# Reordering the last chunk's tail: all second-half compaction on the vector engine, accumulator uses numbered from the step list, one output store

A Trainium2 kernel in raw Bass, reviewed for correctness before it was run.

## The reference

~~~python
import numpy as np
import jax
import jax.numpy as jnp
def _softmax(x, axis=-1):
    return jax.nn.softmax(x, axis=axis)
def _gelu(x):
    return jax.nn.gelu(x, approximate=True)
def _silu(x):
    return jax.nn.silu(x)
def _sigmoid(x):
    return jax.nn.sigmoid(x)
def _layernorm(x, axis=-1, eps=1e-05):
    m = jnp.mean(x, axis=axis, keepdims=True)
    v = jnp.var(x, axis=axis, keepdims=True)
    return (x - m) / jnp.sqrt(v + eps)
def _scatter_add(tgt, idx, src, axis=0):
    return tgt.at[idx].add(src)
def _segment_sum(src, seg, n):
    return jax.ops.segment_sum(src, seg, n)
kernel_name = 'mk_dlrm_tower_d1_rec_r8_925983'
def setup_inputs(seed: int=0):
    np.random.seed(seed)
    _w = jnp.asarray
    def _rec_inputs():
        import jax
        import jax.numpy as jnp
        _tk = jax.random.key(seed)
        dense_ctx = jax.random.normal(jax.random.fold_in(_tk, 190), (512, 16), jnp.float32)
        ids = jnp.stack([jax.random.randint(jax.random.fold_in(_tk, 200 + f), (512,), 0, v, jnp.int32) for f, v in enumerate([12500, 125000, 12500, 1250, 1250, 1000, 1250, 1000, 1250, 1250, 1250, 12500, 12500, 12500, 12500, 1000, 1000, 1000, 1000, 1250, 1000, 12500, 1250, 1000, 1250, 1000, 1000])], axis=1)
        tbl_0 = 0.05 * jax.random.normal(jax.random.fold_in(_tk, 500 + 0), (12500, 128), jnp.float32)
        tbl_1 = 0.05 * jax.random.normal(jax.random.fold_in(_tk, 500 + 1), (125000, 128), jnp.float32)
        tbl_2 = 0.05 * jax.random.normal(jax.random.fold_in(_tk, 500 + 2), (12500, 128), jnp.float32)
        tbl_3 = 0.05 * jax.random.normal(jax.random.fold_in(_tk, 500 + 3), (1250, 128), jnp.float32)
        tbl_4 = 0.05 * jax.random.normal(jax.random.fold_in(_tk, 500 + 4), (1250, 128), jnp.float32)
        tbl_5 = 0.05 * jax.random.normal(jax.random.fold_in(_tk, 500 + 5), (1000, 128), jnp.float32)
        tbl_6 = 0.05 * jax.random.normal(jax.random.fold_in(_tk, 500 + 6), (1250, 128), jnp.float32)
        tbl_7 = 0.05 * jax.random.normal(jax.random.fold_in(_tk, 500 + 7), (1000, 128), jnp.float32)
        tbl_8 = 0.05 * jax.random.normal(jax.random.fold_in(_tk, 500 + 8), (1250, 128), jnp.float32)
        tbl_9 = 0.05 * jax.random.normal(jax.random.fold_in(_tk, 500 + 9), (1250, 128), jnp.float32)
        tbl_10 = 0.05 * jax.random.normal(jax.random.fold_in(_tk, 500 + 10), (1250, 128), jnp.float32)
        tbl_11 = 0.05 * jax.random.normal(jax.random.fold_in(_tk, 500 + 11), (12500, 128), jnp.float32)
        tbl_12 = 0.05 * jax.random.normal(jax.random.fold_in(_tk, 500 + 12), (12500, 128), jnp.float32)
        tbl_13 = 0.05 * jax.random.normal(jax.random.fold_in(_tk, 500 + 13), (12500, 128), jnp.float32)
        tbl_14 = 0.05 * jax.random.normal(jax.random.fold_in(_tk, 500 + 14), (12500, 128), jnp.float32)
        tbl_15 = 0.05 * jax.random.normal(jax.random.fold_in(_tk, 500 + 15), (1000, 128), jnp.float32)
        tbl_16 = 0.05 * jax.random.normal(jax.random.fold_in(_tk, 500 + 16), (1000, 128), jnp.float32)
        tbl_17 = 0.05 * jax.random.normal(jax.random.fold_in(_tk, 500 + 17), (1000, 128), jnp.float32)
        tbl_18 = 0.05 * jax.random.normal(jax.random.fold_in(_tk, 500 + 18), (1000, 128), jnp.float32)
        tbl_19 = 0.05 * jax.random.normal(jax.random.fold_in(_tk, 500 + 19), (1250, 128), jnp.float32)
        tbl_20 = 0.05 * jax.random.normal(jax.random.fold_in(_tk, 500 + 20), (1000, 128), jnp.float32)
        tbl_21 = 0.05 * jax.random.normal(jax.random.fold_in(_tk, 500 + 21), (12500, 128), jnp.float32)
        tbl_22 = 0.05 * jax.random.normal(jax.random.fold_in(_tk, 500 + 22), (1250, 128), jnp.float32)
        tbl_23 = 0.05 * jax.random.normal(jax.random.fold_in(_tk, 500 + 23), (1000, 128), jnp.float32)
        tbl_24 = 0.05 * jax.random.normal(jax.random.fold_in(_tk, 500 + 24), (1250, 128), jnp.float32)
        tbl_25 = 0.05 * jax.random.normal(jax.random.fold_in(_tk, 500 + 25), (1000, 128), jnp.float32)
        tbl_26 = 0.05 * jax.random.normal(jax.random.fold_in(_tk, 500 + 26), (1000, 128), jnp.float32)
        _rk = jax.random.fold_in(_tk, 7)
        W_top1 = 0.0521996 * jax.random.normal(jax.random.fold_in(_tk, 801), (367, 512), jnp.float32)
        W_top2 = 0.0441942 * jax.random.normal(jax.random.fold_in(_tk, 802), (512, 256), jnp.float32)
        W_top3 = 0.0625 * jax.random.normal(jax.random.fold_in(_tk, 803), (256, 1), jnp.float32)
        b_top1 = jnp.zeros((512,), jnp.float32)
        b_top2 = jnp.zeros((256,), jnp.float32)
        return (dense_ctx, ids, tbl_0, tbl_1, tbl_2, tbl_3, tbl_4, tbl_5, tbl_6, tbl_7, tbl_8, tbl_9, tbl_10, tbl_11, tbl_12, tbl_13, tbl_14, tbl_15, tbl_16, tbl_17, tbl_18, tbl_19, tbl_20, tbl_21, tbl_22, tbl_23, tbl_24, tbl_25, tbl_26, W_top1, b_top1, W_top2, b_top2, W_top3)
    dense_ctx, ids, tbl_0, tbl_1, tbl_2, tbl_3, tbl_4, tbl_5, tbl_6, tbl_7, tbl_8, tbl_9, tbl_10, tbl_11, tbl_12, tbl_13, tbl_14, tbl_15, tbl_16, tbl_17, tbl_18, tbl_19, tbl_20, tbl_21, tbl_22, tbl_23, tbl_24, tbl_25, tbl_26, W_top1, b_top1, W_top2, b_top2, W_top3 = _rec_inputs()
    def _L0_rec_setup():
        import jax, jax.numpy as jnp
        import numpy as np
        def _tri_indices(num_feas):
            return np.array([i * num_feas + j for j in range(1, num_feas) for i in range(j)], dtype=np.int32)
        key = jax.random.key(seed)
        batch, num_feas, embed_dim = (2048, 27, 128)
        inputs = jax.random.normal(key, (batch, num_feas, embed_dim), dtype=jnp.float32)
        return {'inputs': inputs, 'num_feas': num_feas}
    _L0_rec_all = _L0_rec_setup()
    _L0_rec_in = {k: v for k, v in _L0_rec_all.items() if k in ()}
    del _L0_rec_all
    return {'dense_ctx': dense_ctx, 'ids': ids, 'tbl_0': tbl_0, 'tbl_1': tbl_1, 'tbl_2': tbl_2, 'tbl_3': tbl_3, 'tbl_4': tbl_4, 'tbl_5': tbl_5, 'tbl_6': tbl_6, 'tbl_7': tbl_7, 'tbl_8': tbl_8, 'tbl_9': tbl_9, 'tbl_10': tbl_10, 'tbl_11': tbl_11, 'tbl_12': tbl_12, 'tbl_13': tbl_13, 'tbl_14': tbl_14, 'tbl_15': tbl_15, 'tbl_16': tbl_16, 'tbl_17': tbl_17, 'tbl_18': tbl_18, 'tbl_19': tbl_19, 'tbl_20': tbl_20, 'tbl_21': tbl_21, 'tbl_22': tbl_22, 'tbl_23': tbl_23, 'tbl_24': tbl_24, 'tbl_25': tbl_25, 'tbl_26': tbl_26, 'W_top1': W_top1, 'b_top1': b_top1, 'W_top2': W_top2, 'b_top2': b_top2, 'W_top3': W_top3}
def reference(dense_ctx, ids, tbl_0, tbl_1, tbl_2, tbl_3, tbl_4, tbl_5, tbl_6, tbl_7, tbl_8, tbl_9, tbl_10, tbl_11, tbl_12, tbl_13, tbl_14, tbl_15, tbl_16, tbl_17, tbl_18, tbl_19, tbl_20, tbl_21, tbl_22, tbl_23, tbl_24, tbl_25, tbl_26, W_top1, b_top1, W_top2, b_top2, W_top3):
    import jax
    import jax.numpy as jnp
    def _L0_rec_ref(inputs, num_feas):
        import jax, jax.numpy as jnp
        import numpy as np
        def _tri_indices(num_feas):
            return np.array([i * num_feas + j for j in range(1, num_feas) for i in range(j)], dtype=np.int32)
        dot = jnp.einsum('bnd,bmd->bnm', inputs, inputs)
        idx = jnp.asarray(_tri_indices(num_feas))
        flat = dot.reshape(inputs.shape[0], num_feas * num_feas)
        return flat[:, idx]
    e = jnp.stack([tbl_0[ids[:, 0]], tbl_1[ids[:, 1]], tbl_2[ids[:, 2]], tbl_3[ids[:, 3]], tbl_4[ids[:, 4]], tbl_5[ids[:, 5]], tbl_6[ids[:, 6]], tbl_7[ids[:, 7]], tbl_8[ids[:, 8]], tbl_9[ids[:, 9]], tbl_10[ids[:, 10]], tbl_11[ids[:, 11]], tbl_12[ids[:, 12]], tbl_13[ids[:, 13]], tbl_14[ids[:, 14]], tbl_15[ids[:, 15]], tbl_16[ids[:, 16]], tbl_17[ids[:, 17]], tbl_18[ids[:, 18]], tbl_19[ids[:, 19]], tbl_20[ids[:, 20]], tbl_21[ids[:, 21]], tbl_22[ids[:, 22]], tbl_23[ids[:, 23]], tbl_24[ids[:, 24]], tbl_25[ids[:, 25]], tbl_26[ids[:, 26]]], axis=1)
    z = _L0_rec_ref(e, 27)
    z = z.reshape(z.shape[0], -1)
    h = jnp.concatenate([z, dense_ctx], axis=1)
    h = jnp.maximum(h @ W_top1 + b_top1, 0.0)
    h = jnp.maximum(h @ W_top2 + b_top2, 0.0)
    y = h @ W_top3
    return y
_drawn_inputs = setup_inputs
def setup_inputs(seed=0):
    import zlib
    import numpy as np
    out = dict(_drawn_inputs(seed))
    spreads = {'b_top1': (0.0, 0.1), 'b_top2': (0.0, 0.1)}
    factors = {}
    for name, (base, spread) in spreads.items():
        noise = np.random.default_rng([zlib.crc32(name.encode()), seed]).standard_normal(out[name].shape)
        drawn = base * np.exp(spread * noise) if base else spread * noise
        out[name] = jnp.asarray(drawn.astype(out[name].dtype))
    for name, factor in factors.items():
        out[name] = (out[name] * factor).astype(out[name].dtype)
    return out
~~~

## The kernel before

This version passed the check below.

~~~python
from collections import namedtuple
from contextlib import ExitStack
import numpy as np
import concourse.bass as bass
from concourse import mybir
F32 = mybir.dt.float32
F16 = mybir.dt.float16
BF16 = mybir.dt.bfloat16
F32R = mybir.dt.float32r
U32 = mybir.dt.uint32
ALU = mybir.AluOpType
ACT = mybir.ActivationFunctionType
P = 128
Q = 32
NQ = P // Q
BANK = 512
ONE_HOT_VOCAB = 1000
F16_EXACT = 2048.0
MAX_ONE_HOT = 10
VP = 125
VQ = ONE_HOT_VOCAB // VP
TR = 3
ACT_FIRST = 7
PR = 3
ER = 3
IW = 2
HS = VQ // IW
WARM = (20, 9, 12)
PART_FROM = 2
SHARES = (0.6, 0.6)
IR = 3
FULL_DMA = VP // 16 * 16
Part = namedtuple("Part", "rows dve_blocks act_blocks tiles")
def pair_blocks(nf, spare):
    blocks, j = [], 1
    while j < nf:
        rows = min(2, nf - j)
        if rows + 1 <= nf - j and spare - 3 >= (nf - j - 3 + 1) // 2:
            rows = 3
        spare -= rows * (rows - 1) // 2
        blocks.append((j, j + rows, j + rows - 1))
        j += rows
    assert spare >= 0
    return blocks
def runs(features):
    out = []
    for i, f in enumerate(features):
        if out and out[-1][1] + out[-1][2] == f:
            out[-1][2] += 1
        else:
            out.append([i, f, 1])
    return out
def build(nc, dense_ctx, ids, tables, w_top1, b_top1, w_top2, b_top2, w_top3, consts, y):
    B, NF = ids.shape
    D = tables[0].shape[1]
    ND = dense_ctx.shape[1]
    N1, N2 = w_top1.shape[1], w_top2.shape[1]
    M1, M2 = N1 // P, N2 // P
    CH = B // P
    assert D == P and NF <= Q
    one_hot = [f for f in range(NF) if tables[f].shape[0] == ONE_HOT_VOCAB][-MAX_ONE_HOT:]
    part_n = len(one_hot) - 1
    NO = len(one_hot)
    look_from = [0] * part_n + [PART_FROM * P]
    gathered = [f for f in range(NF) if f not in one_hot] + [one_hot[part_n]]
    NG = len(gathered)
    batches = [[gathered[i:i + BANK // P] for i in range(0, NG, BANK // P)] for c in range(CH)]
    for c in range(PART_FROM, CH):
        del batches[c][-1][-1]
    NB = len(batches[0])
    assert all(all(b) for b in batches)
    pairs = NF * (NF - 1) // 2
    KT = -(-(pairs + ND) // P)
    blocks = pair_blocks(NF, KT * P - pairs - ND)
    starts = [sum((j1 - j0) * w for j0, j1, w in blocks[:n]) for n in range(len(blocks) + 1)]
    K1 = starts[-1] + ND
    tiles = [(g * P, min((g + 1) * P, K1)) for g in range(KT)]
    spb = Q // 2
    assert spb * NF <= BANK and KT * P <= BANK and len(tiles) == KT
    with ExitStack() as ctx:
        def sb(name, shape, dt=F32):
            return ctx.enter_context(nc.sbuf_tensor(name, shape, dt))
        def psum(name, shape):
            return ctx.enter_context(nc.psum_tensor(name, shape, F32))
        def sem(name):
            return ctx.enter_context(nc.semaphore(name))
        cst = sb("cst", [P, P + VQ])
        ident, row_no = cst[:, 0:P], cst[:, P:P + VQ]
        ids_sb = sb("ids_sb", [P, CH, NF], ids.dtype)
        ids_f = sb("ids_f", [P, CH, NF])
        ids_t = sb("ids_t", [NF, B], F16)
        ident16 = sb("ident16", [NF, NF], F16)
        warm = sb("warm", [P, P], BF16)
        emb = sb("emb", [P, ER, NG, D])
        emb_t = sb("emb_t", [P, B, NF])
        table = sb("table", [P, TR, VQ, D])
        hi = sb("hi", [P, PR, VQ, D], F32R)
        lo = sb("lo", [P, PR, VQ, D], F32R)
        id_row = sb("id_row", [P, IR, IW, B])
        hot = sb("hot", [P, 2, VQ, B], F32R)
        z = sb("z", [P, 2, NF, Q])
        zc = sb("zc", [P, CH, KT * P])
        zt = sb("zt", [P, KT, B])
        w1 = sb("w1", [P, KT, N1])
        w2 = sb("w2", [P, M1, N2])
        w3 = sb("w3", [P, M2])
        b1 = sb("b1", [P, M1])
        b2 = sb("b2", [P, M2])
        h1 = sb("h1", [P, M1, B])
        h2 = sb("h2", [P, M2, B])
        y_row = sb("y_row", [1, B])
        ps_emb = psum("ps_emb", [P, 2, BANK])
        ps_gram = psum("ps_gram", [P, 2, BANK])
        ps_z = psum("ps_z", [P, BANK])
        ps_bc = psum("ps_bc", [P, BANK])
        ps_acc = psum("ps_acc", [P, 2, BANK])
        ids_in = sem("ids_in")
        cst_in = sem("cst_in")
        dense_in = sem("dense_in")
        w_in = sem("w_in")
        table_in = [sem(f"table_in{n}") for n in range(NO)]
        rows_in = [[sem(f"rows_in{c}_{i}") for i in range(NB)] for c in range(CH)]
        y_out = sem("y_out")
        w1_zero = sem("w1_zero")
        init_done = sem("init_done")
        ids_f_ready = sem("ids_f_ready")
        ids_t_done = sem("ids_t_done")
        ids_t_ready = sem("ids_t_ready")
        bcast_done = sem("bcast_done")
        id_row_ready = sem("id_row_ready")
        hi_ready = sem("hi_ready")
        lo_ready = sem("lo_ready")
        hot_ready = sem("hot_ready")
        hot_used = sem("hot_used")
        acc_done = sem("acc_done")
        acc_read = sem("acc_read")
        emb_tr = sem("emb_tr")
        emb_read = [sem("emb_read_dve"), sem("emb_read_act")]
        gram_done = sem("gram_done")
        z_ready = sem("z_ready")
        zc_dve = sem("zc_dve")
        zc_act = sem("zc_act")
        zt_done = sem("zt_done")
        zt_ready = sem("zt_ready")
        ranges = [(c * P, (c + 1) * P) for c in range(CH)]
        USES = M1 + M2 + 1
        edge = sum(at < P for at in starts[:-1])
        def part(a, b, share, of_tiles):
            own = a + round((b - a) * share)
            return Part((blocks[a][0], blocks[b - 1][1]), range(a, own), range(own, b), of_tiles)
        whole = [part(0, len(blocks), 2 / 3, range(KT))]
        halves = [part(0, edge, SHARES[0], range(0, 1)), part(edge, len(blocks), SHARES[1], range(1, KT))]
        parts = [halves if c == CH - 1 else whole for c in range(CH)]
        w1_rows = []
        for at, (j0, j1, w) in zip(starts, blocks):
            w1_rows += [(at + (j - j0) * w, j * (j - 1) // 2, j) for j in range(j0, j1)]
        w1_rows.append((starts[-1], pairs, ND))
        w1_rows = [(max(at, a), first + max(at, a) - at, min(at + n, b) - max(at, a))
                   for at, first, n in w1_rows for a, b in tiles if at < b and at + n > a]
        steps = []
        units, all_tiles = range(M1), range(KT)
        def prepare(n, what):
            if n < NO:
                steps.append((what, n))
        def turns(n):
            for _ in range(n):
                t = sum(s[0] == "turn" for s in steps)
                steps.append(("turn", t // NB, t % NB))
        steps += [("parts", 0), ("ids", 0), ("hot", 0), ("ids", 1), ("parts", 1), ("hot", 1)]
        for n in range(NO):
            prepare(n + 2, "parts")
            steps.append(("look", n))
            prepare(n + 2, "ids")
            prepare(n + 2, "hot")
            if n >= 2:
                turns(1)
        turns(2 * NB - (NO - 2))
        steps += [("gram", 0), ("products", 0, 0), ("compact", 0, 0)]
        turns(2)
        steps += [("gram", 1), ("zt", 0, 0), ("products", 1, 0)]
        turns(1)
        steps += [("first", 0, units, all_tiles), ("compact", 1, 0), ("second", 0, 0), ("second", 0, 1), ("zt", 1, 0),
                  ("last", 0), ("first", 1, units, all_tiles)]
        turns(2)
        steps += [("second", 1, 0), ("gram", 2), ("products", 2, 0), ("second", 1, 1), ("compact", 2, 0)]
        turns(1)
        steps += [("last", 1), ("zt", 2, 0)]
        turns(2)
        steps += [("first", 2, units, all_tiles)]
        turns(2)
        steps += [("gram", 3), ("products", 3, 0), ("products", 3, 1), ("compact", 3, 0), ("second", 2, 0),
                  ("second", 2, 1), ("zt", 3, 0), ("first", 3, units[:2], all_tiles[:1]), ("compact", 3, 1),
                  ("last", 2), ("zt", 3, 1), ("first", 3, units[2:], all_tiles[:1]),
                  ("first", 3, units, all_tiles[1:]), ("second", 3, 0), ("second", 3, 1), ("last", 3)]
        assert steps.count(("turn", CH - 1, NB - 1)) == 1
        def copier(t):
            return 1 if t < ACT_FIRST or t % 2 else 0
        def copies(t, who):
            return sum(copier(x) == who for x in range(t))
        weight_count = 16 * (len(w1_rows) + 4)
        block = ctx.enter_context(nc.Block())
        @block.sync
        def _(sp):
            sp.dma_start(ids_sb[:], ids.rearrange("(c p) f -> p c f", p=P)).then_inc(ids_in, 16)
            for n, f in enumerate(one_hot):
                if n >= TR:
                    sp.wait_ge(lo_ready, n - TR + 1)
                src = tables[f].rearrange("(p q) d -> p q d", q=VQ)
                for a, b in ((0, FULL_DMA), (FULL_DMA, VP)):
                    sp.dma_start(table[a:b, n % TR], src[a:b]).then_inc(table_in[n], 16)
            sp.dma_start(zc[:, :, starts[-1]:K1], dense_ctx.rearrange("(c p) e -> p c e", p=P)
                         ).then_inc(dense_in, 16)
            with nc.allow_non_contiguous_dma(reason="biases and last weights, one value per partition"):
                sp.dma_start(b1[:], b_top1.rearrange("(m p) -> p m", p=P)).then_inc(w_in, 16)
                sp.dma_start(b2[:], b_top2.rearrange("(m p) -> p m", p=P)).then_inc(w_in, 16)
                sp.dma_start(w3[:], w_top3.rearrange("(m p) o -> p (m o)", p=P)).then_inc(w_in, 16)
            sp.dma_start(w2[:], w_top2.rearrange("(m p) n -> p m n", p=P)).then_inc(w_in, 16)
            sp.wait_ge(w1_zero, 1)
            for at, first, n in w1_rows:
                g, p0 = at // P, at % P
                sp.dma_start(w1[p0:p0 + n, g, :], w_top1[first:first + n, :]).then_inc(w_in, 16)
            for r, (b0, bn) in enumerate(ranges):
                sp.wait_ge(acc_read, NO + USES * (r + 1))
                sp.dma_start(y[b0:bn, :].rearrange("b o -> o b"), y_row[0:1, b0:bn]).then_inc(y_out, 16)
            sp.wait_ge(y_out, 16 * len(ranges))
        @block.gpsimd
        def _(pool):
            pool.memset(w1[:], 0.0).then_inc(w1_zero, 1)
            pool.wait_ge(ids_in, 16)
            for c in range(CH):
                for i, batch in enumerate(batches[c]):
                    if c >= ER:
                        pool.wait_ge(emb_tr, (c - ER) * NB + i + 1)
                    for s, f in enumerate(batch):
                        index = ids_sb[:, c, f:f + 1].bitcast(U32)
                        pool.indirect_dma_start(emb[:, c % ER, i * (BANK // P) + s, :], None, tables[f],
                                                bass.IndirectOffsetOnAxis(ap=index, axis=0)
                                                ).then_inc(rows_in[c][i], 16)
        def emb_t_copy(eng_copy, c, i):
            src = ps_emb[:, (c * NB + i) % 2, :].rearrange("p (f b) -> p b f", b=P)
            for at, f, n in runs(batches[c][i]):
                last = eng_copy(emb_t[:, c * P:(c + 1) * P, f:f + n], src[:, :, at:at + n])
            return last
        def compact(eng_copy, c, n):
            j0, j1, w = blocks[n]
            return eng_copy(zc[:, c, starts[n]:starts[n + 1]].rearrange("p (j i) -> p j i", i=w), z[:, c % 2, j0:j1, 0:w])
        def first_sum(r, m):
            n = ranges[r][1] - ranges[r][0]
            if r < len(ranges) - 1:
                return ps_acc[:, (NO + USES * r + m) % 2, 0:n]
            return (ps_emb, ps_gram)[m // 2][:, m % 2, 0:n]
        @block.tensor
        def _(pe):
            def keep_warm(n):
                for _ in range(n):
                    pe.matmul(ps_emb[:, 0, 0:P], warm[:], warm[:], start=True, stop=True)
            def turn_ids():
                pe.wait_ge(cst_in, 16)
                pe.wait_ge(init_done, 2)
                pe.wait_ge(ids_f_ready, 1)
                for c in range(CH):
                    last = pe.transpose(ps_z[0:NF, c * P:(c + 1) * P], ids_f[:, c, :], ident)
                last.then_inc(ids_t_done, 1)
            def broadcast_ids(n):
                pe.wait_ge(ids_t_ready, 1)
                if n >= 2:
                    pe.wait_ge(id_row_ready, n - 1)
                f = one_hot[n]
                pe.matmul((ps_z, ps_bc)[n % 2][:, 0:B], ident16[:, f:f + 1].to_broadcast([NF, P]), ids_t[:, :],
                          start=True, stop=True).then_inc(bcast_done, 1)
            def look_up(n):
                b0 = look_from[n]
                if n == 0:
                    keep_warm(WARM[2])
                pe.wait_ge(lo_ready, n + 1)
                if n >= 2:
                    pe.wait_ge(acc_read, n - 1)
                for k in range(HS):
                    pe.wait_ge(hot_ready, HS * n + k + 1)
                    for q in range(IW * k, IW * (k + 1)):
                        for part in (hi, lo):
                            last = pe.matmul(ps_acc[:, n % 2, b0:B], part[0:VP, n % PR, q, :], hot[0:VP, n % 2, q, b0:B],
                                             start=(q == 0 and part is hi), stop=(q == VQ - 1 and part is lo))
                    if k < HS - 1:
                        last.then_inc(hot_used, 1)
                last.then_inc(acc_done, 1)
            def turn_rows(c, i):
                t = c * NB + i
                pe.wait_ge(cst_in, 16)
                pe.wait_ge(rows_in[c][i], 16 * len(batches[c][i]))
                if t >= 2:
                    pe.wait_ge(emb_read[copier(t - 2)], copies(t - 1, copier(t - 2)))
                for s in range(len(batches[c][i])):
                    last = pe.transpose(ps_emb[:, t % 2, s * P:(s + 1) * P], emb[:, c % ER, i * (BANK // P) + s, :], ident)
                last.then_inc(emb_tr, 1)
            def gram(c):
                if c == 0:
                    pe.wait_ge(init_done, 3)
                    pe.wait_ge(acc_read, NO)
                else:
                    pe.wait_ge(z_ready, c)
                for who in range(2):
                    if copies((c + 1) * NB, who):
                        pe.wait_ge(emb_read[who], copies((c + 1) * NB, who))
                for s in range(Q):
                    for k in range(NQ):
                        e = emb_t[:, c * P + k * Q + s, :]
                        out = ps_gram[k * Q:k * Q + NF, s // spb, s % spb * NF:(s % spb + 1) * NF]
                        last = pe.matmul(out, e, e, start=True, stop=True, tile_position=(0, k * Q))
                last.then_inc(gram_done, 1)
            def turn_products(c, i):
                pe.wait_ge(zc_dve, c + i + 1)
                pe.wait_ge(zc_act, c + i + 1)
                if c == 0:
                    pe.wait_ge(dense_in, 16)
                    pe.wait_ge(id_row_ready, NO)
                elif i == 0:
                    pe.wait_ge(zt_ready, KT * c)
                for g in parts[c][i].tiles:
                    a, b = tiles[g]
                    last = pe.transpose((ps_z, ps_bc)[i][0:b - a, g * P:(g + 1) * P], zc[:, c, a:b], ident)
                last.then_inc(zt_done, 1)
            def first_layer(r, of_units, of_tiles):
                b0, bn = ranges[r]
                u = NO + USES * r
                if r == 0:
                    pe.wait_ge(w_in, weight_count)
                for m in of_units:
                    for g in of_tiles:
                        if m == of_units[0]:
                            pe.wait_ge(zt_ready, KT * r + g + 1)
                        if g == 0 and r < len(ranges) - 1:
                            pe.wait_ge(acc_read, u + m - 1)
                        a, b = tiles[g]
                        last = pe.matmul(first_sum(r, m), w1[0:b - a, g, m * P:(m + 1) * P], zt[0:b - a, g, b0:bn],
                                         start=(g == 0), stop=(g == KT - 1))
                    if g == KT - 1:
                        last.then_inc(acc_done, 1)
            def second_layer(r, m2):
                b0, bn = ranges[r]
                n = bn - b0
                u = NO + USES * r + M1 + m2
                if r < len(ranges) - 1:
                    pe.wait_ge(acc_read, u - 1)
                for m in range(M1):
                    if m2 == 0:
                        pe.wait_ge(acc_read, NO + USES * r + m + 1)
                    last = pe.matmul(ps_acc[:, u % 2, 0:n], w2[:, m, m2 * P:(m2 + 1) * P], h1[:, m, b0:bn],
                                     start=(m == 0), stop=(m == M1 - 1))
                last.then_inc(acc_done, 1)
            def last_layer(r):
                b0, bn = ranges[r]
                n = bn - b0
                u = NO + USES * r + M1 + M2
                for m2 in range(M2):
                    pe.wait_ge(acc_read, NO + USES * r + M1 + m2 + 1)
                    last = pe.matmul(ps_acc[0:1, u % 2, 0:n], w3[:, m2:m2 + 1], h2[:, m2, b0:bn],
                                     start=(m2 == 0), stop=(m2 == M2 - 1))
                last.then_inc(acc_done, 1)
            pe.wait_ge(init_done, 1)
            keep_warm(WARM[0])
            turn_ids()
            keep_warm(WARM[1])
            take = {"ids": broadcast_ids, "look": look_up, "turn": turn_rows, "gram": gram, "zt": turn_products,
                    "first": first_layer, "second": second_layer, "last": last_layer}
            for what, *which in steps:
                if what in take:
                    take[what](*which)
        @block.vector
        def _(dve):
            def low_part(n):
                dve.wait_ge(hi_ready, n + 1)
                if n >= PR:
                    dve.wait_ge(acc_done, n - PR + 1)
                dve.tensor_tensor(lo[0:VP, n % PR], table[0:VP, n % TR], hi[0:VP, n % PR].bitcast(F32),
                                  ALU.subtract).then_inc(lo_ready, 1)
            def make_hot(n):
                b0 = look_from[n]
                dve.wait_ge(id_row_ready, n + 1)
                if n == 0:
                    dve.wait_ge(cst_in, 16)
                for k in range(HS):
                    if n >= 2:
                        if k < HS - 1:
                            dve.wait_ge(hot_used, (HS - 1) * (n - 2) + k + 1)
                        else:
                            dve.wait_ge(acc_done, n - 1)
                    dve.tensor_scalar(hot[0:VP, n % 2, IW * k:IW * (k + 1), b0:B], id_row[0:VP, n % IR, :, b0:B],
                                      row_no[0:VP, IW * k:IW * k + 1], None, ALU.is_equal).then_inc(hot_ready, 1)
            def copy_rows(c, i):
                t = c * NB + i
                if copier(t) == 0:
                    dve.wait_ge(emb_tr, t + 1)
                    emb_t_copy(dve.tensor_copy, c, i).then_inc(emb_read[0], 1)
            def products(c, i):
                j0, j1 = parts[c][i].rows
                if i == 0:
                    dve.wait_ge(gram_done, c + 1)
                    if c >= 2:
                        dve.wait_ge(zc_act, c - 1)
                src = ps_gram[:, :, 0:spb * NF].rearrange("p h (s j) -> p j h s", j=NF)
                dve.transpose(z[:, c % 2, j0:j1, :], src[:, j0:j1]).then_inc(z_ready, 1)
                dve.wait_ge(z_ready, c + i + 1)
                for n in parts[c][i].dve_blocks:
                    last = compact(dve.tensor_copy, c, n)
                last.then_inc(zc_dve, 1)
            def copy_zt(c, i):
                dve.wait_ge(zt_done, c + i + 1)
                for g in parts[c][i].tiles:
                    a, b = tiles[g]
                    dve.tensor_copy(zt[0:b - a, g, c * P:(c + 1) * P], (ps_z, ps_bc)[i][0:b - a, g * P:(g + 1) * P]
                                    ).then_inc(zt_ready, 1)
            dve.memset(warm[:], 0.0).then_inc(init_done, 1)
            dve.memset(ps_z[:], 0.0).then_inc(init_done, 1)
            dve.memset(ps_gram[:], 0.0).then_inc(init_done, 1)
            dve.wait_ge(ids_in, 16)
            dve.tensor_copy(ids_f[:], ids_sb[:]).then_inc(ids_f_ready, 1)
            dve.wait_ge(cst_in, 16)
            dve.tensor_copy(ident16[:], ident[0:NF, 0:NF])
            dve.wait_ge(ids_t_done, 1)
            dve.tensor_scalar(ids_t[:], ps_z[0:NF, 0:B], F16_EXACT, None, ALU.min).then_inc(ids_t_ready, 1)
            take = {"parts": low_part, "hot": make_hot, "turn": copy_rows, "products": products, "zt": copy_zt}
            for what, *which in steps:
                if what in take:
                    take[what](*which)
        @block.scalar
        def _(act):
            def copy(out, in_):
                return act.activation(out, in_, ACT.Copy)
            def high_part(n):
                act.wait_ge(table_in[n], 32)
                if n >= PR:
                    act.wait_ge(acc_done, n - PR + 1)
                copy(hi[0:VP, n % PR], table[0:VP, n % TR]).then_inc(hi_ready, 1)
            def copy_id_row(n):
                act.wait_ge(bcast_done, n + 1)
                if n >= IR:
                    act.wait_ge(hot_ready, HS * (n - IR + 1))
                for k in range(IW):
                    last = act.activation(id_row[:, n % IR, k, :], (ps_z, ps_bc)[n % 2][:, 0:B], ACT.Copy, bias=float(-k))
                last.then_inc(id_row_ready, 1)
            def looked_up(n):
                act.wait_ge(acc_done, n + 1)
                b0 = look_from[n]
                copy(emb_t[:, b0:B, one_hot[n]], ps_acc[:, n % 2, b0:B]).then_inc(acc_read, 1)
            def copy_rows(c, i):
                t = c * NB + i
                if copier(t) == 1:
                    act.wait_ge(emb_tr, t + 1)
                    emb_t_copy(copy, c, i).then_inc(emb_read[1], 1)
            def compact_products(c, i):
                act.wait_ge(z_ready, c + i + 1)
                for n in parts[c][i].act_blocks:
                    last = compact(copy, c, n)
                last.then_inc(zc_act, 1)
            def first_layer(r, of_units, of_tiles):
                b0, bn = ranges[r]
                u = NO + USES * r
                if KT - 1 not in of_tiles:
                    return
                if r == 0:
                    act.wait_ge(w_in, weight_count)
                for m in of_units:
                    act.wait_ge(acc_done, u + m + 1)
                    act.activation(h1[:, m, b0:bn], first_sum(r, m), ACT.Relu, bias=b1[:, m:m + 1]).then_inc(acc_read, 1)
            def second_layer(r, m2):
                b0, bn = ranges[r]
                n = bn - b0
                u = NO + USES * r + M1 + m2
                act.wait_ge(acc_done, u + 1)
                act.activation(h2[:, m2, b0:bn], ps_acc[:, u % 2, 0:n], ACT.Relu,
                               bias=b2[:, m2:m2 + 1]).then_inc(acc_read, 1)
            def last_layer(r):
                b0, bn = ranges[r]
                n = bn - b0
                u = NO + USES * r + M1 + M2
                act.wait_ge(acc_done, u + 1)
                copy(y_row[0:1, b0:bn], ps_acc[0:1, u % 2, 0:n]).then_inc(acc_read, 1)
            act.dma_start(cst[:], consts).then_inc(cst_in, 16)
            take = {"ids": copy_id_row, "parts": high_part, "look": looked_up, "turn": copy_rows,
                    "compact": compact_products, "first": first_layer, "second": second_layer, "last": last_layer}
            for what, *which in steps:
                if what in take:
                    take[what](*which)
N_TABLES = 27
_INS = ["dense_ctx", "ids"] + [f"tbl_{f}" for f in range(N_TABLES)] + ["W_top1", "b_top1", "W_top2", "b_top2", "W_top3"]
def kernel(**inputs):
    import numpy as _np
    import concourse.bacc as _bacc
    from concourse import mybir as _mybir
    from concourse.bass_utils import run_bass_kernel_spmd as _run
    nc = _bacc.Bacc("TRN2", target_bir_lowering=False, num_devices=1)
    arrays, aps = {}, {}
    def give(name, a):
        arrays[f"in_{name}"] = a
        aps[name] = nc.dram_tensor(f"in_{name}", a.shape, _mybir.dt.from_np(a.dtype), kind="ExternalInput").ap()
    for name in _INS:
        give(name, _np.ascontiguousarray(inputs[name]))
    give("consts", _np.concatenate([_np.eye(P, dtype=_np.float32),
                                    _np.arange(P * VQ, dtype=_np.float32).reshape(P, VQ)], axis=1))
    batch = inputs["ids"].shape[0]
    y = nc.dram_tensor("out_y", (batch, 1), _mybir.dt.float32, kind="ExternalOutput").ap()
    build(nc, aps["dense_ctx"], aps["ids"], [aps[f"tbl_{f}"] for f in range(N_TABLES)], aps["W_top1"], aps["b_top1"],
          aps["W_top2"], aps["b_top2"], aps["W_top3"], aps["consts"], y)
    r = _run(nc, [arrays], core_ids=[0])
    return r.results[0]["out_y"]
~~~

## The change

The change shortens the end of the kernel, where only the last batch chunk remains. The vector engine takes all of the second half's compaction, both transposes of the last chunk run back to back, and the last layer of chunk 2 moves behind the second layer of chunk 3. Because the accumulator uses no longer follow a fixed stride per chunk, they are numbered by walking `steps`, and banks and waits are derived from `number`. The four small output stores become one store of the whole row.

~~~diff
--- before.py
+++ after.py
@@ -26,9 +26,9 @@
 IW = 2
 HS = VQ // IW
 WARM = (20, 9, 12)
 PART_FROM = 2
-SHARES = (0.6, 0.6)
+SHARES = (0.6, 1)
 IR = 3
 FULL_DMA = VP // 16 * 16
 Part = namedtuple("Part", "rows dve_blocks act_blocks tiles")
 def pair_blocks(nf, spare):
@@ -142,9 +142,8 @@
         zc_act = sem("zc_act")
         zt_done = sem("zt_done")
         zt_ready = sem("zt_ready")
         ranges = [(c * P, (c + 1) * P) for c in range(CH)]
-        USES = M1 + M2 + 1
         edge = sum(at < P for at in starts[:-1])
         def part(a, b, share, of_tiles):
             own = a + round((b - a) * share)
             return Part((blocks[a][0], blocks[b - 1][1]), range(a, own), range(own, b), of_tiles)
@@ -188,12 +187,19 @@
         turns(2)
         steps += [("first", 2, units, all_tiles)]
         turns(2)
         steps += [("gram", 3), ("products", 3, 0), ("products", 3, 1), ("compact", 3, 0), ("second", 2, 0),
-                  ("second", 2, 1), ("zt", 3, 0), ("first", 3, units[:2], all_tiles[:1]), ("compact", 3, 1),
-                  ("last", 2), ("zt", 3, 1), ("first", 3, units[2:], all_tiles[:1]),
-                  ("first", 3, units, all_tiles[1:]), ("second", 3, 0), ("second", 3, 1), ("last", 3)]
+                  ("second", 2, 1), ("zt", 3, 0), ("zt", 3, 1), ("compact", 3, 1), ("first", 3, units, all_tiles[:1]),
+                  ("first", 3, units, all_tiles[1:]), ("second", 3, 0), ("second", 3, 1), ("last", 2), ("last", 3)]
         assert steps.count(("turn", CH - 1, NB - 1)) == 1
+        numbered = []
+        for what, *which in steps:
+            if what in ("look", "second", "last"):
+                numbered.append((what, *which))
+            elif what == "first" and KT - 1 in which[2]:
+                numbered += [("first", which[0], m) for m in which[1]]
+        number = {key: u for u, key in enumerate(numbered)}
+        assert [number["look", n] for n in range(NO)] == list(range(NO))
         def copier(t):
             return 1 if t < ACT_FIRST or t % 2 else 0
         def copies(t, who):
             return sum(copier(x) == who for x in range(t))
@@ -218,12 +224,11 @@
             sp.wait_ge(w1_zero, 1)
             for at, first, n in w1_rows:
                 g, p0 = at // P, at % P
                 sp.dma_start(w1[p0:p0 + n, g, :], w_top1[first:first + n, :]).then_inc(w_in, 16)
-            for r, (b0, bn) in enumerate(ranges):
-                sp.wait_ge(acc_read, NO + USES * (r + 1))
-                sp.dma_start(y[b0:bn, :].rearrange("b o -> o b"), y_row[0:1, b0:bn]).then_inc(y_out, 16)
-            sp.wait_ge(y_out, 16 * len(ranges))
+            sp.wait_ge(acc_read, len(numbered))
+            sp.dma_start(y.rearrange("b o -> o b"), y_row[:]).then_inc(y_out, 16)
+            sp.wait_ge(y_out, 16)
         @block.gpsimd
         def _(pool):
             pool.memset(w1[:], 0.0).then_inc(w1_zero, 1)
             pool.wait_ge(ids_in, 16)
@@ -246,9 +251,9 @@
             return eng_copy(zc[:, c, starts[n]:starts[n + 1]].rearrange("p (j i) -> p j i", i=w), z[:, c % 2, j0:j1, 0:w])
         def first_sum(r, m):
             n = ranges[r][1] - ranges[r][0]
             if r < len(ranges) - 1:
-                return ps_acc[:, (NO + USES * r + m) % 2, 0:n]
+                return ps_acc[:, number["first", r, m] % 2, 0:n]
             return (ps_emb, ps_gram)[m // 2][:, m % 2, 0:n]
         @block.tensor
         def _(pe):
             def keep_warm(n):
@@ -309,9 +314,9 @@
                         last = pe.matmul(out, e, e, start=True, stop=True, tile_position=(0, k * Q))
                 last.then_inc(gram_done, 1)
             def turn_products(c, i):
                 pe.wait_ge(zc_dve, c + i + 1)
-                pe.wait_ge(zc_act, c + i + 1)
+                pe.wait_ge(zc_act, c + 1)
                 if c == 0:
                     pe.wait_ge(dense_in, 16)
                     pe.wait_ge(id_row_ready, NO)
                 elif i == 0:
@@ -321,40 +326,40 @@
                     last = pe.transpose((ps_z, ps_bc)[i][0:b - a, g * P:(g + 1) * P], zc[:, c, a:b], ident)
                 last.then_inc(zt_done, 1)
             def first_layer(r, of_units, of_tiles):
                 b0, bn = ranges[r]
-                u = NO + USES * r
                 if r == 0:
                     pe.wait_ge(w_in, weight_count)
                 for m in of_units:
                     for g in of_tiles:
                         if m == of_units[0]:
                             pe.wait_ge(zt_ready, KT * r + g + 1)
                         if g == 0 and r < len(ranges) - 1:
-                            pe.wait_ge(acc_read, u + m - 1)
+                            pe.wait_ge(acc_read, number["first", r, m] - 1)
                         a, b = tiles[g]
                         last = pe.matmul(first_sum(r, m), w1[0:b - a, g, m * P:(m + 1) * P], zt[0:b - a, g, b0:bn],
                                          start=(g == 0), stop=(g == KT - 1))
                     if g == KT - 1:
                         last.then_inc(acc_done, 1)
             def second_layer(r, m2):
                 b0, bn = ranges[r]
                 n = bn - b0
-                u = NO + USES * r + M1 + m2
+                u = number["second", r, m2]
                 if r < len(ranges) - 1:
                     pe.wait_ge(acc_read, u - 1)
                 for m in range(M1):
                     if m2 == 0:
-                        pe.wait_ge(acc_read, NO + USES * r + m + 1)
+                        pe.wait_ge(acc_read, number["first", r, m] + 1)
                     last = pe.matmul(ps_acc[:, u % 2, 0:n], w2[:, m, m2 * P:(m2 + 1) * P], h1[:, m, b0:bn],
                                      start=(m == 0), stop=(m == M1 - 1))
                 last.then_inc(acc_done, 1)
             def last_layer(r):
                 b0, bn = ranges[r]
                 n = bn - b0
-                u = NO + USES * r + M1 + M2
+                u = number["last", r]
+                pe.wait_ge(acc_read, u - 1)
                 for m2 in range(M2):
-                    pe.wait_ge(acc_read, NO + USES * r + M1 + m2 + 1)
+                    pe.wait_ge(acc_read, number["second", r, m2] + 1)
                     last = pe.matmul(ps_acc[0:1, u % 2, 0:n], w3[:, m2:m2 + 1], h2[:, m2, b0:bn],
                                      start=(m2 == 0), stop=(m2 == M2 - 1))
                 last.then_inc(acc_done, 1)
             pe.wait_ge(init_done, 1)
@@ -448,33 +453,34 @@
                 if copier(t) == 1:
                     act.wait_ge(emb_tr, t + 1)
                     emb_t_copy(copy, c, i).then_inc(emb_read[1], 1)
             def compact_products(c, i):
+                if not parts[c][i].act_blocks:
+                    return
                 act.wait_ge(z_ready, c + i + 1)
                 for n in parts[c][i].act_blocks:
                     last = compact(copy, c, n)
                 last.then_inc(zc_act, 1)
             def first_layer(r, of_units, of_tiles):
                 b0, bn = ranges[r]
-                u = NO + USES * r
                 if KT - 1 not in of_tiles:
                     return
                 if r == 0:
                     act.wait_ge(w_in, weight_count)
                 for m in of_units:
-                    act.wait_ge(acc_done, u + m + 1)
+                    act.wait_ge(acc_done, number["first", r, m] + 1)
                     act.activation(h1[:, m, b0:bn], first_sum(r, m), ACT.Relu, bias=b1[:, m:m + 1]).then_inc(acc_read, 1)
             def second_layer(r, m2):
                 b0, bn = ranges[r]
                 n = bn - b0
-                u = NO + USES * r + M1 + m2
+                u = number["second", r, m2]
                 act.wait_ge(acc_done, u + 1)
                 act.activation(h2[:, m2, b0:bn], ps_acc[:, u % 2, 0:n], ACT.Relu,
                                bias=b2[:, m2:m2 + 1]).then_inc(acc_read, 1)
             def last_layer(r):
                 b0, bn = ranges[r]
                 n = bn - b0
-                u = NO + USES * r + M1 + M2
+                u = number["last", r]
                 act.wait_ge(acc_done, u + 1)
                 copy(y_row[0:1, b0:bn], ps_acc[0:1, u % 2, 0:n]).then_inc(acc_read, 1)
             act.dma_start(cst[:], consts).then_inc(cst_in, 16)
             take = {"ids": copy_id_row, "parts": high_part, "look": looked_up, "turn": copy_rows,
~~~

## The check

The check is the build for the chip, then a run in the instruction-level simulator with its race detector on. The run must end, and the outputs must be finite and agree with the reference within bounds. The ways it can end:

A. it passes
B. a data race: two accesses to the same memory (SBUF, PSUM or DRAM) that nothing orders, a PSUM bank conflict among them
C. a semaphore race: a wait that different increments can meet, or an increment or clear that is not ordered with a wait and can change what the wait sees
D. deadlock or hang: instructions wait on each other for ever, whether the build finds the cycle, the simulator stops, or the run times out
E. NaN or inf turns up in an output or on the way
F. wrong values: finite, but they differ from the reference by more than the check allows
G. a read of memory that was never written or still holds another tile's data, or an access out of bounds
H. the build refuses the kernel: no space, an operand or instruction that the hardware rules do not allow, or a check of the builder such as low-precision accumulation
I. the chip stops the program with an error

## The review, before the run

Numbers used: NO=10, NB=5, KT=3, M1=4, M2=2 and 12 blocks. `starts` is 0, 9, 27, 43, 63, 87, 115, 147, 183, 223, 267, 315, 367, so `edge`=7 and K1=383.

**Accumulator numbering.** Walking `steps` gives:
- looks 0–9
- chunk 0: first 10–13, second 14–15, last 16
- chunk 1: 17–20, 21–22, 23
- chunk 2: first 24–27, second 28–29
- chunk 3: first 30–33, second 34–35
- last 2 = 36, last 3 = 37

PE increments `acc_done` and ACT increments `acc_read` while walking the same list. Both skip or count the split `first` by the same test, `KT - 1`. So count u+1 always means use u, and each semaphore has one incrementing engine. No `USES` or stale `u` remains.

**`ps_acc` banks.** In the tail, bank 0 serves 28, 34, 36 and bank 1 serves 29, 35, 37.
- `second(3,0)` has no `u - 1` wait, but waits `number["first", r, m] + 1` = 31..34, so 28 and 29 are already read.
- `second(3,1)` inherits that.
- `last(2)` executes the new `pe.wait_ge(acc_read, u - 1)` = 35, so 34 has left bank 0.
- `last(3)` waits 36, so 35 has left bank 1.

Without that new wait, `last(2)` could overwrite 34 in bank 0, because its h2 waits are only 29 and 30. PE writes and ACT reads therefore stay in different banks.

**`ps_emb` and `ps_gram` reused by `first(3)`.** This place deserves the least trust, since `units` 2 and 3 now start together with 0 and 1.
- `ps_gram` is read by both DVE transposes of chunk 3. `zt(3,1)` precedes `first` on PE and waits `zc_dve` ≥ 5, which DVE raises only after the second transpose.
- `ps_emb` was drained before `gram(3)` by the two `emb_read` waits.
- The four open sums lie in four separate banks. By the Trainium skill's PSUM page, a starting matmul clears bits only in its own bank, so the tile-0 partial sums survive until tiles 1 and 2.

**Empty ACT share.** `SHARES[1]` = 1 gives own = 7+5 = 12, so `act_blocks` is `range(12, 12)`. `compact_products` returns before `last` would be unbound and adds no increment. `zc_act` ends at 4.
- PE waits `c + 1`: 1, 2, 3, then 4 for both halves.
- `zc_dve` reaches 5 and its wait is `c + i + 1`.
- Tile 0 needs blocks 0–6. Tiles 1–2 need block 6 (ACT, count 4) and 7–11 (DVE, count 5). All are covered.

**`z` reuse.** DVE waits `zc_act` ≥ 2 before overwriting `z[:, 1]`, so ACT has finished chunk 1. ACT compacts rows 1–16 of chunk 3 while DVE transposes rows 17–26, which are disjoint. DVE waits on `z_ready` ≥ 5 before compacting its own transpose.

**Back-to-back transposes.** `zt(3,0)` writes `ps_z` after `zt_ready` ≥ 9. `zt(3,1)` writes `ps_bc`, whose last ACT read was ordered at chunk 0 by `id_row_ready`. DVE copies the first while PE fills the other bank. `zt_ready` reaches 10, 11, 12 as `first` needs.

**Deadlock.** ACT does compact(3,0), second(2), first(3), second(3), last 2, last 3. PE does gram 3, second(2), both `zt`, then the same tail. DVE does both products, then both copies. Each wait points to an earlier step in the common list or to earlier work of the same step, so no cycle exists.

**h1, h2.** `second` waits for each first-layer read and `last` for each second-layer read, by number.

**Output.** SP waits `acc_read` ≥ 38, so all four slices of `y_row` are written. The store is [1,512] on both sides, contiguous in DRAM, and is awaited with 16.

**Numerics and reads of unwritten memory.** Arithmetic, summation order and dtypes are unchanged. Column 383 of `zc` is never read.

Chances: A 94%, B 2%, C 0.5%, D 1%, E 0.3%, F 0.7%, G 0.5%, H 0.8%, I 0.2%.

Forecast: A

## The result

The version passed the check.

## Why

The version passed, so the simulator's race detector found no unordered access and every wait was met. No run with a part left out is shown. What each line prevents therefore comes from reading, and every slip named below is not run.

**Numbering the accumulator uses.** `number` is built by walking `steps`, the list that PE and ACT also walk. Looks take 0–9, chunk 0 takes 10–16, chunk 1 takes 17–23, and chunk 2's first and second layers take 24–29. Chunk 3 takes 30–35, then `("last", 2)` is 36 and `("last", 3)` is 37.

The split first layer is counted once, by `KT - 1 in which[2]`. PE increments under `if g == KT - 1`, and ACT returns under `if KT - 1 not in of_tiles`, so the three agree. Had the old stride remained, chunk 3's first layer would have been numbered 31–34 while running as uses 30–33. ACT's wait for unit 3 would then have been 35, a count that PE raises only at the end of `("second", 3, 0)`, which itself waits for ACT's reads, so by reading the two would have waited for each other.

**The accumulator banks in the tail.** Bank 0 serves 28, 34 and 36; bank 1 serves 29, 35 and 37. The first layer of chunk 3 lies elsewhere, in `ps_emb` and `ps_gram`.
- Use 34's first matmul follows the wait on `number["first", r, m] + 1` at `m` = 0, which is 31, so 28 and 29 have been read.
- Use 36 needs `pe.wait_ge(acc_read, u - 1)`, which is 35, so 34 has been read. Its own input waits are only 29 and 30.
- Without that new line, PE could write bank 0 while ACT still read use 34.
- Use 37 waits for 36 in the same way, so 35 has left bank 1.

**The empty ACT share.** `SHARES = (0.6, 1)` gives the second half `range(7, 12)` on DVE and `range(12, 12)` on ACT. `if not parts[c][i].act_blocks:` returns before `last.then_inc(zc_act, 1)`, so `zc_act` ends at 4.

PE's wait became `pe.wait_ge(zc_act, c + 1)`, which is 4 for both halves of chunk 3. With the old `c + i + 1`, PE would have waited for 5, a count that nobody reaches. Without the early return, `last` would have had no value when the kernel was built.

Block 6 spans columns 115–147, so it feeds tiles 0 and 1. ACT writes it, and the count of 4 covers it for both transposes.

**PSUM reused by the last first layer.** Units 2 and 3 write `ps_gram`, from which DVE transposes. PE issues `("zt", 3, 1)` before that layer. It waits for `zc_dve` of 5, which DVE raises only after both transposes of chunk 3. Even if `("first", 3, units, all_tiles[:1])` stood before `("zt", 3, 1)`, its wait for `zt_ready` of 10 would hold PE back from `ps_gram`, because DVE makes that copy after `("products", 3, 1)`, where it waits for `z_ready` of 5.

The four open sums take four banks. By the Trainium skill's PSUM page, a starting matmul clears the written-bits of its own bank only, so the tile-0 sums remain for tiles 1 and 2.

**Back-to-back transposes.** The two halves write different banks through `(ps_z, ps_bc)[i]`. DVE can therefore copy the first while PE writes the second.

**The output.** `acc_read` receives 10 + 16 + 8 + 4 = 38 increments, all from ACT, and `len(numbered)` is 38. The single store starts only after all four parts of `y_row` are written, and SP awaits its 16.

The evidence does not settle whether the new order is faster, nor how close any wait comes to being redundant.

## On a chip

No run on a chip is shown. The Trainium skill's PSUM page says that two engines in one bank and quadrant at once raise an error there, so the tail relies on waits such as `pe.wait_ge(acc_read, u - 1)` holding under real timing as they do in the simulator. Whether the last layer's new place shortens the run is also open, as no timing is shown.

## The review in hindsight

The review forecast A, and that is the result. The deciding step was to write out the numbers of all 38 accumulator uses and then list the users of each `ps_acc` bank in the tail. This showed that `last(2)` had lost the ordering its old place gave it. It also showed that the new wait for 35 supplies that ordering again.

The second strong step was counting `zc_act` to 4 and comparing it with PE's changed wait. The empty share, the early return and the wait had to change together, and the review checked all three.

One detail is loose. The review says "ACT compacts rows 1–16 of chunk 3", but `SHARES[0]` of 0.6 over 7 blocks gives DVE blocks 0–3 and ACT blocks 4–6, which are rows 11–16. The conclusion that these are disjoint from rows 17–26 still holds. The deadlock paragraph is brief, resting on the claim that each wait points to an earlier step in the common list or to earlier work of the same step, but the counts given elsewhere in the review support it for the changed waits.

## What to carry to other kernels

When a step is moved past others that share alternating banks, renumber every use with real values and list the users of each bank in the new order. A wait that was implied by the old place may have to be written out, as `last_layer` does here with `u - 1`. When a share of work becomes empty, follow its semaphore: every wait on it must be checked against the count that is now reached, and code that uses the result of a loop's last trip must be skipped. Deriving banks and wait counts from the list that the incrementing engines walk helps to keep them in step, but it does not by itself order the reuse of a bank.
